# A change to a kernel

A Trainium2 kernel in raw Bass. Each change is traced through the code before it is run; then its result is given, and at the end why.

## The inputs

From the reference program:

~~~python
kernel_name = 'mk_conv_seq_d2_conv_nchw512_r4_c5bf84'
~~~

The reference program's inputs, by name, type and shape:

~~~text
x: float32 [8, 128, 32, 32]
L0_conv_ln1_g: float32 [128]
L0_conv_ln1_b: float32 [128]
L0_conv_in_w: float32 [384, 128]
L0_conv_in_b: float32 [384]
L0_conv_out_w: float32 [128, 128]
L0_conv_out_b: float32 [128]
L0_conv_ln2_g: float32 [128]
L0_conv_ln2_b: float32 [128]
L0_conv_fc1_w: float32 [256, 128]
L0_conv_fc1_b: float32 [256]
L0_conv_fc2_w: float32 [128, 256]
L0_conv_fc2_b: float32 [128]
L1_conv_wq: float32 [64, 128]
L1_conv_bq: float32 [64]
L1_conv_wk: float32 [64, 128]
L1_conv_bk: float32 [64]
L1_conv_wv: float32 [64, 128]
L1_conv_bv: float32 [64]
L1_conv_wo: float32 [128, 64]
L1_conv_bo: float32 [128]
~~~

## The kernel

This version passes the check below. Parts that the changes do not touch are left out, as marked.

~~~python
from contextlib import ExitStack
import concourse.bass as bass
from concourse import mybir
F32 = mybir.dt.float32
F32R = mybir.dt.float32r
BF16 = mybir.dt.bfloat16
ACT = mybir.ActivationFunctionType
ALU = mybir.AluOpType
AXIS_X = mybir.AxisListType.X
IMAGES, C, SIDE = 8, 128, 32
WIN = 8
KEYS = WIN * WIN
TOKENS = SIDE * SIDE
HALF = TOKENS // 2
WH = HALF // KEYS
PAIRS = WH // 2
HEADS, DH = 8, 16
QUADS = 4
HIDDEN = 256
E = 64
EPS = 1e-5
SCORE_SCALE = DH ** -0.5
VB = DH + 1
Q_, K_, O_, F1_, F2_ = 0, 1, 2, 3, 5
# ... lines 25 to 33 left out
    def half(self, c):
        return Half(self, c)
    def image(self, c, times=1):
        return self.number(times, times * (c + 1))
    def follows(self, c):
        return not isinstance(self.i, int) or self.i + c >= 0
class Half:
    def __init__(self, loop, c):
        self.loop, self.c, self.par = loop, c, c % 2
    def n(self, back=0, times=1):
        return self.loop.number(2 * times, times * (self.c - back + 1))
    def of_parity(self, back=0, times=1):
        return self.loop.number(times, times * ((self.c - back) // 2 + 1))
    def follows(self, back):
        return not isinstance(self.loop.i, int) or 2 * self.loop.i + self.c - back >= 0
def build(nc, x, ln1_g, ln1_b, in_w, in_b, out_w, out_b, ln2_g, ln2_b, fc1_w, fc1_b, fc2_w, fc2_b,
          wq, bq, wk, bk, wv, bv, wo, bo, out):
    ctx = ExitStack()
    with ctx:
        def sb(name, shape, dt=F32):
            return ctx.enter_context(nc.sbuf_tensor(name, shape, dt))
        def sem(name):
            return ctx.enter_context(nc.semaphore(name))
        def sems(name, n):
            return [sem(f"{name}{k}") for k in range(n)]
# ... lines 59 to 68 left out
        wT = sb("wT", [128, 10, C])
# ... lines 70 to 75 left out
        out_b2 = sb("out_b2", [128, 1])
        head_a = sb("head_a", [128, 2])
        ident = sb("ident", [128, 128])
# ... lines 79 to 86 stand in the diff
        xn_tok = sb("xn_tok", [128, 4, C])
        xn = sb("xn", [C, HALF])
        xn_h = sb("xn_h", [C, HALF], F32R)
        xn_l = sb("xn_l", [C, HALF], F32R)
        q_h = sb("q_h", [C, HALF], F32R)
        q_l = sb("q_l", [C, HALF], F32R)
        k_h = sb("k_h", [C, HALF], F32R)
        k_l = sb("k_l", [C, HALF], F32R)
        v_tok = sb("v_tok", [128, PAIRS, C])
        qd_h = sb("qd_h", [C, 2, QUADS, HALF], F32R)
        qd_l = sb("qd_l", [C, 2, QUADS, HALF], F32R)
# ... lines 98 to 104 stand in the diff
        o_tok = sb("o_tok", [128, PAIRS, C])
        o_h = sb("o_h", [C, HALF], F32R)
        o_l = sb("o_l", [C, HALF], F32R)
        y1 = sb("y1", [C, HALF])
        stats2 = sb("stats2", [128, 4, 6])
        mv2 = sb("mv2", [128, 4, 2])
        rstd2 = sb("rstd2", [128, 4])
        yn_tok = sb("yn_tok", [128, 4, C])
        yn_h = sb("yn_h", [C, HALF], F32R)
        yn_l = sb("yn_l", [C, HALF], F32R)
# ... lines 115 to 117 left out
        y2 = sb("y2", [C, HALF])
        y2_h = sb("y2_h", [C, 2, HALF], F32R)
        y2_l = sb("y2_l", [C, 2, HALF], F32R)
        kv_tok = sb("kv_tok", [128, 2, 4, 2 * E])
# ... lines 122 to 126 left out
        d_col = sb("d_col", [C, 1])
        out_sb = sb("out_sb", [C, 2, HALF])
        def bank(name, dt=F32):
            return ctx.enter_context(nc.psum_tensor(name, [128, 512], dt))
        p_score = bank("p_score")
        p_scoreT = bank("p_scoreT")
        p_attn = bank("p_attn")
        p_a = [bank("p_a0"), bank("p_a1")]
        p_c = [bank("p_c0"), bank("p_c1")]
        p_d = bank("p_d")
        w_dma = sem("w_dma")
        const_set, ident_set, const_ready = sem("const_set"), sem("ident_set"), sem("const_ready")
        wT_ready, wT_kept, bias_ready, bias_kept = sem("wT_ready"), sem("wT_kept"), sem("bias_ready"), sem("bias_kept")
# ... lines 140 to 146 stand in the diff
        q_ready, q_high, q_low, k_ready, k_high, k_low = (
# ... lines 148 to 154 stand in the diff
        oT_ready, o_high, o_low, proj_ready, y1_ready = (
            sem("oT_ready"), sem("o_high"), sem("o_low"), sem("proj_ready"), sem("y1_ready"))
        yT_ready, ln2_stats, ln2_mv, ln2_var, ln2_rstd, yn_tok_set = (
            sem("yT_ready"), sem("ln2_stats"), sem("ln2_mv"), sem("ln2_var"), sem("ln2_rstd"), sem("yn_tok_set"))
        ynT_ready, yn_high, yn_low = sem("ynT_ready"), sem("yn_high"), sem("yn_low")
        fc1_ready, hid_high, hid_full, hid_low = sems("fc1_ready", 2), sems("hid_high", 2), sems("hid_full", 2), sems("hid_low", 2)
        fc2_ready, y2_ready, y2_high, y2_low = sem("fc2_ready"), sem("y2_ready"), sem("y2_high"), sem("y2_low")
        kv_ready, kv_kept = sem("kv_ready"), sem("kv_kept")
        kvT_ready, kvT_kept, bT_ready, bT_kept = sem("kvT_ready"), sem("kvT_kept"), sem("bT_ready"), sem("bT_kept")
        mT_ready, mT_kept, m_high, m_low, d_kept = sem("mT_ready"), sem("mT_kept"), sem("m_high"), sem("m_low"), sem("d_kept")
        fin_ready, fin_kept = sems("fin_ready", 2), sems("fin_kept", 2)
        out_dma = sems("out_dma", 2)
        pool_waits, pe_waits, dve_waits = sem("pool_waits"), sem("pe_waits"), sem("dve_waits")
# ... lines 168 to 173 stand in the diff
            step_even(first, more=True, c=False)
            step_odd(first, more=True, d=False)
            with eng.Fori(1, IMAGES - 1) as i:
                body = Loop(eng, i)
                step_even(body, more=True, c=True)
                step_odd(body, more=True, d=True)
# ... lines 180 to 184 left out
        def _(sp):
            def load(dst, src):
                sp.dma_start(dst, src).then_inc(w_dma, 16)
            def column(v, n=1):
                return v.rearrange("(n p) -> p n", n=n)
            x_rows = x.rearrange("b c (h row) win -> b h c (row win)", h=2)
# ... lines 191 to 199 stand in the diff
            load(in_w_rows[:], in_w.rearrange("(n p) c -> p n c", n=3))
            load(out_w_rows[:], out_w)
# ... lines 202 to 207 left out
            with nc.allow_non_contiguous_dma(reason="biases and gains, one element per partition"):
# ... lines 209 to 211 left out
                             (FC2B, fc2_b), (BO, bo)):
                    load(col(k), column(v))
# ... lines 214 to 219 stand in the diff
                    sp.wait_ge(scoreT_ready[PAIRS - 1], h.n(2))
                for j in range(QUADS):
                    head_pair = slice(32 * j, 32 * j + 32)
                    sp.dma_start(qd_h[head_pair, h.par, j, :].bitcast(F32), q_h[head_pair, :].bitcast(F32)).then_inc(q_dma, 16)
                sp.wait_ge(q_low, h.n())
# ... lines 225 to 227 left out
            def spread_v(h):
# ... lines 229 to 232 left out
                for a in range(2):
                    for win in range(2):
                        sp.dma_start(slot[64 * a:64 * a + 64, :, win, a, 0:KEYS],
                                     v_tok[64 * win:64 * win + 64, :, 64 * a:64 * a + 64]).then_inc(v_dma, 16)
            def store(loop, c):
                for half in range(2):
                    dst = out.rearrange("b c (h row) win -> b h c (row win)", h=2)[loop.number(1, c), half]
# ... lines 240 to 258 stand in the diff
            def epilogue(loop):
                store(loop, 0)
                for half in range(2):
                    sp.wait_ge(out_dma[half], 16 * IMAGES)
            images(sp, prologue, step_even, step_odd, epilogue)
        @block.gpsimd
        def _(pool):
            pool.memset(ident[:], 0.0).then_inc(ident_set, 1)
            pool.wait_ge(ident_set, 1)
            pool.affine_select(out=ident[:], in_=ident[:], compare_op=ALU.not_equal, fill=1.0, base=0,
                               pattern=[[-1, 128]], channel_multiplier=1).then_inc(ident_set, 1)
            pool.wait_ge(ident_set, 2)
            pool.tensor_scalar(neg_ident[:], ident[:], -1.0, None, ALU.mult).then_inc(const_ready, 1)
# ... lines 272 to 294 stand in the diff
                    pool.wait_ge(read, h.n(1))
                waited()
# ... lines 297 to 335 stand in the diff
                rstd(h, mv1, ln1_mv, ln1_var, rstd1, ln1_rstd, xn_tok_set)
# ... lines 337 to 378 stand in the diff
            def three_passes(dst, blocks, moving):
                passes = [(weight, moving_part) for (b_h, b_l), (m_h, m_l) in zip(blocks, moving)
                          for weight, moving_part in ((b_h, m_h), (b_h, m_l), (b_l, m_h))]
                for k, (weight, moving_part) in enumerate(passes):
                    last = pe.matmul(dst, weight, moving_part, start=k == 0, stop=k == len(passes) - 1)
                return last
            def weights(b):
                return wh[:, b, :], wl[:, b, :]
            def load_weights():
# ... lines 388 to 392 left out
                for k, weight in enumerate(blocks):
                    pe.transpose(banks[k // 4][:, C * (k % 4):C * (k % 4) + C], weight, ident[:])
                pe.transpose(p_attn[0:E, C:2 * C], wo_rows[:], ident[:]).then_inc(wT_ready, 1)
                pe.wait_ge(wT_kept, 1)
                for k, (b, v) in enumerate(((0, B1), (1, B1), (2, B1), (4, B2), (5, B2))):
                    last = pe.matmul(p_d[:, k:k + 1], wT[:, b, :], col(v), start=True, stop=True)
                last.then_inc(bias_ready, 1)
# ... lines 400 to 410 stand in the diff
                if h.follows(1):
                    pe.wait_ge(k_high, h.n(1))
                if h.follows(1):
                    pe.wait_ge(k_low, h.n(1))
                for t in range(4):
                    last = pe.transpose(p_a[1][:, C * t:C * t + C], xn_tok[:, t, :], ident[:])
                last.then_inc(xnT_ready, 1)
            def a_q(h):
                pe.wait_ge(xn_high, h.n())
                pe.wait_ge(xn_low, h.n())
                three_passes(p_a[0][:], [weights(Q_)], [(xn_h[:], xn_l[:])]).then_inc(q_ready, 1)
            def a_k(h):
                pe.wait_ge(xn_full, h.n())
                three_passes(p_a[1][:], [weights(K_)], [(xn_h[:], xn_l[:])]).then_inc(k_ready, 1)
            def a_v(h):
                pe.wait_ge(q_high, h.n())
                pe.wait_ge(q_low, h.n())
                for p in range(PAIRS):
                    last = pe.matmul(p_a[0][:, C * p:C * p + C], xn[:, C * p:C * p + C], wv_cols[:],
                                     start=True, stop=True)
                last.then_inc(v_ready, 1)
# ... lines 432 to 462 left out
            def b_attn(h, p):
# ... lines 464 to 470 left out
                for win in range(2):
                    for j in range(QUADS):
                        last = pe.matmul(p_attn[64 * win:64 * win + 64, 2 * VB * j:2 * VB * (j + 1)],
                                         probs[:, p % 2, win, j, :],
                                         vd[:, h.par, 2 * p + win, :, :, j].rearrange("row a d -> row (a d)"),
                                         start=True, stop=True)
                last.then_inc(attn_ready[p], 1)
# ... lines 478 to 502 stand in the diff
                pe.wait_ge(yn_low, h.n())
                three_passes(p_c[t][:], [weights(F1_ + t)], [(yn_h[:], yn_l[:])]).then_inc(fc1_ready[t], 1)
            def c_fc2(h):
                pe.wait_ge(hid_high[0], h.n())
                pe.wait_ge(hid_low[0], h.n())
                pe.wait_ge(hid_high[1], h.n())
                pe.wait_ge(hid_low[1], h.n())
                three_passes(p_c[0][:], [weights(F2_), weights(F2_ + 1)],
                             [(hid_h[:, t], hid_l[:, t]) for t in range(2)]).then_inc(fc2_ready, 1)
# ... lines 512 to 518 stand in the diff
                pe.wait_ge(kv_kept, loop.number(2, 2 * c + 2))
                if loop.follows(c - 1):
                    pe.wait_ge(fin_kept[1], loop.image(c - 1))
                for n in range(8):
                    tile = kv_tok[:, n // 4, n % 4]
                    last = pe.matmul(p_d[0:E, 0:E], tile[:, E:2 * E], tile[:, 0:E], start=n == 0, stop=n == 7)
# ... lines 525 to 542 left out
            def prologue(loop):
# ... lines 544 to 547 left out
                a_back(a)
                pe.wait_ge(w_ready, 1)
# ... lines 550 to 610 stand in the diff
                c_fc1(c, 0)
                c_fc1(c, 1)
                c_fc2(c)
                c_kv(c)
# ... lines 615 to 621 left out
        def _(act):
            def a_xn(h):
                act.wait_ge(xnT_ready, h.n())
                if h.follows(1):
# ... lines 626 to 633 stand in the diff
                    act.wait_ge(q_dma, h.n(1, times=16 * 2 * QUADS))
                act.activation(q_h[:], p_a[0][:], ACT.Identity, bias=qkv_b[:, 0:1]).then_inc(q_high, 1)
            def a_k(h):
                act.wait_ge(k_ready, h.n())
                if h.follows(1):
                    act.wait_ge(kd_ready, h.n(1))
                act.activation(k_h[:], p_a[1][:], ACT.Identity, bias=qkv_b[:, 1:2]).then_inc(k_high, 1)
            def a_v(h):
                act.wait_ge(v_ready, h.n())
                if h.follows(1):
                    act.wait_ge(v_dma, h.n(1, times=16 * 4))
                act.activation(v_tok[:], p_a[0][:], ACT.Copy).then_inc(v_kept, 1)
            def b_exp(h, p):
                act.wait_ge(scoreT_ready[p], h.n())
                if p < 2:
                    if h.follows(1):
                        act.wait_ge(attn_ready[p + 2], h.n(1))
                else:
# ... lines 652 to 667 stand in the diff
                    act.wait_ge(fc2_ready, h.n(1))
                if h.follows(1):
                    act.wait_ge(hid_low[t], h.n(1))
                act.activation(hid_h[:, t], p_c[t][:], ACT.Silu, bias=fc1_b2[:, t:t + 1]).then_inc(hid_high[t], 1)
                act.activation(hid[:, t], p_c[t][:], ACT.Silu, bias=fc1_b2[:, t:t + 1]).then_inc(hid_full[t], 1)
            def d_out(loop, c, half):
# ... lines 674 to 683 stand in the diff
                a_xn(a)
# ... lines 685 to 724 stand in the diff
        @block.vector
        def _(dve):
# ... lines 727 to 759 left out
            def statistics(h, src, ready, stats, stats_set, mv, mv_set, read):
# ... lines 761 to 768 left out
                for t in range(4):
                    last = dve.bn_aggr(mv[:, t, :], stats[:, t, :])
                last.then_inc(mv_set, 1)
            def normalise(h, dst, src, mv, rstd, rstd_set, done, read):
                dve.wait_ge(rstd_set, h.n())
                if h.follows(1):
                    dve.wait_ge(read, h.n(1))
                for t in range(4):
                    last = dve.tensor_scalar(dst[:, t, :], src[:, C * t:C * t + C], mv[:, t, 0:1], rstd[:, t:t + 1],
                                             ALU.subtract, ALU.mult)
                last.then_inc(done, 1)
            def a_stats(h):
                statistics(h, p_a[0], xT_ready, stats1, ln1_stats, mv1, ln1_mv, xn_tok_set)
            def a_norm(h):
                normalise(h, xn_tok, p_a[0], mv1, rstd1, ln1_rstd, xn_tok_set, xnT_ready)
            def a_xn(h):
# ... lines 785 to 791 stand in the diff
                    dve.wait_ge(q_dma, h.n(1, times=16 * 2 * QUADS))
                dve.scalar_tensor_tensor(q_l[:], p_a[0][:], qkv_b[:, 0:1], q_h[:].bitcast(F32),
                                         ALU.add, ALU.subtract).then_inc(q_low, 1)
            def a_k(h):
                dve.wait_ge(k_high, h.n())
                if h.follows(1):
# ... lines 798 to 811 stand in the diff
                if p == 0:
                    if h.follows(1):
                        dve.wait_ge(oT_ready, h.n(1))
                heads = p_attn[:, 0:HEADS * VB].rearrange("row (h d) -> row h d", h=HEADS)
                dve.reciprocal(inv_sum[:], heads[:, :, DH]).then_inc(inv_ready[p], 1)
                dve.wait_ge(inv_ready[p], h.n())
                dve.tensor_tensor(o_tok[:, p, :].rearrange("row (h d) -> row h d", h=HEADS), heads[:, :, 0:DH],
                                  inv_sum[:].unsqueeze(2).to_broadcast([128, HEADS, DH]), ALU.mult
                                  ).then_inc(o_tok_ready[p], 1)
            def c_o(h):
# ... lines 822 to 839 stand in the diff
                    dve.wait_ge(y2_low, h.n(1))
                dve.wait_ge(y1_ready, h.n())
                dve.scalar_tensor_tensor(y2[:], p_c[0][:], col(FC2B), y1[:], ALU.add, ALU.add).then_inc(y2_ready, 1)
            def c_kv(h):
# ... lines 844 to 850 stand in the diff
                dve.tensor_scalar(kvT[:], p_d[0:E, 0:E], 1.0 / TOKENS, None, ALU.mult).then_inc(kvT_kept, 1)
            def d_bT(loop, c):
                dve.wait_ge(bT_ready, loop.image(c))
                dve.tensor_copy(bT[:], p_d[0:E, 0:C]).then_inc(bT_kept, 1)
            def d_mT(loop, c):
# ... lines 856 to 865 left out
                dve.tensor_tensor(m_l[:], mT[:], m_h[:].bitcast(F32), ALU.subtract).then_inc(m_low, 1)
            def prologue(loop):
                a = loop.half(0)
                a_stats(a)
                load_weights()
# ... lines 871 to 923 stand in the diff
                c_yn(c)
                c_y2(c)
                c_kv(c)
# ... lines 927 to 947 left out
~~~

## The check

Each version is built for the chip and then run in the instruction-level simulator with its race detector on. The run must end, and the outputs must be finite and agree with the reference within bounds. A version can fail by a data race, a semaphore race, a deadlock, NaN or inf, wrong values, a read of memory that it has not written, or a refusal by the build. The simulator fills memory that was never written with NaN and refuses most reads of bytes that still belong to an earlier tile.

## Change 1, to the kernel above

~~~diff
--- before.py
+++ after.py
@@ -79,8 +79,7 @@
         neg_ident = sb("neg_ident", [128, 128], BF16)
         minus_half = sb("minus_half", [128, 4])
         x_in = sb("x_in", [C, 2, HALF])
-        x_win = sb("x_win", [C, HALF])
-        x_res = sb("x_res", [C, 2, HALF])
+        x_keep = sb("x_keep", [C, 2, HALF])
         stats1 = sb("stats1", [128, 4, 6])
         mv1 = sb("mv1", [128, 4, 2])
         rstd1 = sb("rstd1", [128, 4])
@@ -98,7 +97,7 @@
         kd_h = sb("kd_h", [C, 2, WH, 2, KEYS], F32R)
         kd_l = sb("kd_l", [C, 2, WH, 2, KEYS], F32R)
         vd = sb("vd", [128, 2, WH, 2, VB, QUADS])
-        row_max = sb("row_max", [128, HEADS])
+        row_max = sb("row_max", [128, 2, HEADS])
         max_wide = sb("max_wide", [128, 2, HEADS, KEYS], BF16)
         probs = sb("probs", [128, 2, 2, QUADS, KEYS])
         inv_sum = sb("inv_sum", [128, HEADS])
@@ -140,7 +139,7 @@
         ob_ready, ob_kept, w_scaled, w_high, w_ready = (
             sem("ob_ready"), sem("ob_kept"), sem("w_scaled"), sem("w_high"), sem("w_ready"))
         x_dma = sems("x_dma", 2)
-        x_win_set, x_res_set = sem("x_win_set"), sem("x_res_set")
+        keep_dma = sems("keep_dma", 2)
         xT_ready, ln1_stats, ln1_mv, ln1_var, ln1_rstd, xn_tok_set = (
             sem("xT_ready"), sem("ln1_stats"), sem("ln1_mv"), sem("ln1_var"), sem("ln1_rstd"), sem("xn_tok_set"))
         xnT_ready, xn_high, xn_low, xn_full = sem("xnT_ready"), sem("xn_high"), sem("xn_low"), sem("xn_full")
@@ -148,7 +147,7 @@
             sem("q_ready"), sem("q_high"), sem("q_low"), sem("k_ready"), sem("k_high"), sem("k_low"))
         v_ready, v_kept = sem("v_ready"), sem("v_kept")
         q_dma, v_dma = sem("q_dma"), sem("v_dma")
-        kd_ready = sem("kd_ready")
+        kd_high, kd_ready = sem("kd_high"), sem("kd_ready")
         score_ready, max_ready, max_wide_ready = sems("score_ready", 4), sems("max_ready", 4), sems("max_wide_ready", 4)
         scoreT_ready, probs_ready = sems("scoreT_ready", 4), sems("probs_ready", 4)
         attn_ready, inv_ready, o_tok_ready = sems("attn_ready", 4), sems("inv_ready", 4), sems("o_tok_ready", 4)
@@ -168,6 +167,10 @@
         W_LOADS = 20
         def col(k, n=1, rows=128):
             return cols[0:rows, k:k + n]
+        def in_windows(half, v):
+            return half.rearrange("p (v win row c) -> p v win row c", v=2, win=4, row=WIN)[:, v]
+        def in_rows(half, v):
+            return half.rearrange("p (v row win c) -> p v win row c", v=2, row=WIN, win=4)[:, v]
         def images(eng, prologue, step_even, step_odd, epilogue):
             prologue(Loop(eng, 0))
             first, last = Loop(eng, 0), Loop(eng, IMAGES - 1)
@@ -191,9 +194,9 @@
             def load_x(h):
                 src = x_rows[h.loop.number(1, h.c // 2), h.par]
                 if h.follows(2):
-                    sp.wait_ge(x_win_set, h.n(2))
+                    sp.wait_ge(xT_ready, h.n(2))
                 if h.follows(2):
-                    sp.wait_ge(x_res_set, h.n(2))
+                    sp.wait_ge(keep_dma[h.par], h.of_parity(2, times=16))
                 sp.dma_start(x_in[:, h.par, :], src).then_inc(x_dma[h.par], 16)
             first = Loop(sp, 0)
             load_x(first.half(0))
@@ -214,6 +217,11 @@
                 load(col(BQ, rows=E), column(bq))
             load(kv_bias[:, 0:E], bass.AP(bk.tensor, 0, [[0, 128], [1, E]]))
             load(kv_bias[:, E:2 * E], bass.AP(bv.tensor, 0, [[0, 128], [1, E]]))
+            def keep_x(h):
+                sp.wait_ge(x_dma[h.par], h.of_parity(times=16))
+                if h.follows(2):
+                    sp.wait_ge(y1_ready, h.n(2))
+                sp.dma_start(x_keep[:, h.par, :], x_in[:, h.par, :]).then_inc(keep_dma[h.par], 16)
             def spread_q(h):
                 sp.wait_ge(q_high, h.n())
                 if h.follows(2):
@@ -240,19 +248,22 @@
                     sp.wait_ge(fin_kept[half], loop.image(c))
                     sp.dma_start(dst, out_sb[:, half, :]).then_inc(out_dma[half], 16)
             def prologue(loop):
+                load_x(loop.half(1))
                 sp.wait_ge(const_set, 7)
+                keep_x(loop.half(0))
                 spread_q(loop.half(0))
                 spread_v(loop.half(0))
-                load_x(loop.half(1))
             def step_even(loop, more, c):
                 if more:
                     load_x(loop.half(2))
                 spread_q(loop.half(1))
+                keep_x(loop.half(1))
                 spread_v(loop.half(1))
             def step_odd(loop, more, d):
                 if more:
                     load_x(loop.half(3))
                     spread_q(loop.half(2))
+                    keep_x(loop.half(2))
                     spread_v(loop.half(2))
                 if d:
                     store(loop, -1)
@@ -272,23 +283,6 @@
             pool.memset(minus_half[:], -0.5).then_inc(const_ready, 1)
             def waited():
                 pool.sem_inc(pool_waits, 1)
-            def windows(h):
-                return x_in[:, h.par, :].rearrange("p (v row win c) -> p v win row c", v=2, row=WIN, win=4)
-            def order(h):
-                pool.wait_ge(x_dma[h.par], h.of_parity(times=16))
-                if h.follows(1):
-                    pool.wait_ge(xT_ready, h.n(1))
-                waited()
-                dst = x_win[:].rearrange("p (v win row c) -> p v win row c", v=2, win=4, row=WIN)
-                pool.tensor_copy(dst[:, 0], windows(h)[:, 0])
-                pool.tensor_copy(dst[:, 1], windows(h)[:, 1]).then_inc(x_win_set, 1)
-            def residual(h):
-                if h.follows(2):
-                    pool.wait_ge(y1_ready, h.n(2))
-                waited()
-                dst = x_res[:, h.par, :].rearrange("p (v win row c) -> p v win row c", v=2, win=4, row=WIN)
-                pool.tensor_scalar(dst[:, 0], windows(h)[:, 0], out_b2[:, 0:1], None, ALU.add)
-                pool.tensor_scalar(dst[:, 1], windows(h)[:, 1], out_b2[:, 0:1], None, ALU.add).then_inc(x_res_set, 1)
             def rstd(h, mv, mv_set, var_set, out_, out_set, read):
                 pool.wait_ge(mv_set, h.n())
                 if h.follows(1):
@@ -297,39 +291,13 @@
                 pool.tensor_scalar(out_[:], mv[:, :, 1], EPS, None, ALU.add).then_inc(var_set, 1)
                 pool.wait_ge(var_set, h.n())
                 pool.tensor_tensor(out_[:], out_[:], minus_half[:], ALU.pow).then_inc(out_set, 1)
-            def spread_k(h):
-                if h.follows(2):
-                    pool.wait_ge(scoreT_ready[PAIRS - 1], h.n(2))
-                for src, dst, ready in ((k_h, kd_h, k_high), (k_l, kd_l, k_low)):
-                    pool.wait_ge(ready, h.n())
-                    waited()
-                    for a in range(2):
-                        last = pool.tensor_scalar(dst[:, h.par, :, a, :],
-                                                  src[:].bitcast(F32).rearrange("p (win k) -> p win k", k=KEYS),
-                                                  head_a[:, a:a + 1], None, ALU.mult)
-                last.then_inc(kd_ready, 1)
-            def widen(h, p):
-                pool.wait_ge(max_ready[p], h.n())
-                if p < 2:
-                    if h.follows(1):
-                        pool.wait_ge(scoreT_ready[p + 2], h.n(1))
-                else:
-                    pool.wait_ge(scoreT_ready[p - 2], h.n())
-                waited()
-                pool.tensor_copy(max_wide[:, p % 2], row_max[:].unsqueeze(2).to_broadcast([128, HEADS, KEYS])
-                                 ).then_inc(max_wide_ready[p], 1)
             def hidden_low(h, t):
                 pool.wait_ge(hid_high[t], h.n())
                 pool.wait_ge(hid_full[t], h.n())
                 if h.follows(1):
                     pool.wait_ge(fc2_ready, h.n(1))
                 pool.tensor_tensor(hid_l[:, t], hid[:, t], hid_h[:, t].bitcast(F32), ALU.subtract).then_inc(hid_low[t], 1)
-            def y2_split(h):
-                pool.wait_ge(y2_ready, h.n())
-                if h.follows(2):
-                    pool.wait_ge(fin_ready[h.par], h.of_parity(2))
-                waited()
-                pool.tensor_copy(y2_h[:, h.par], y2[:]).then_inc(y2_high, 1)
+            def y2_low_part(h):
                 pool.wait_ge(y2_high, h.n())
                 pool.tensor_tensor(y2_l[:, h.par], y2[:], y2_h[:, h.par].bitcast(F32), ALU.subtract).then_inc(y2_low, 1)
             def rstd1_of(h):
@@ -337,42 +305,28 @@
             def rstd2_of(h):
                 rstd(h, mv2, ln2_mv, ln2_var, rstd2, ln2_rstd, yn_tok_set)
             def prologue(loop):
-                a = loop.half(0)
-                order(a)
-                rstd1_of(a)
-                pool.wait_ge(ob_kept, 1)
-                residual(a)
-                spread_k(a)
-            def step(loop, b, with_a, with_c):
-                a, c = loop.half(b.c + 1), loop.half(b.c - 1)
-                if with_a:
-                    order(a)
-                widen(b, 0)
+                rstd1_of(loop.half(0))
+            def step(loop, b, with_a, with_c, with_tail):
+                a, c, tail = loop.half(b.c + 1), loop.half(b.c - 1), loop.half(b.c - 2)
                 if with_a:
                     rstd1_of(a)
-                widen(b, 1)
-                if with_a:
-                    residual(a)
+                if with_tail:
+                    y2_low_part(tail)
                 if with_c:
                     rstd2_of(c)
-                widen(b, 2)
-                if with_a:
-                    spread_k(a)
-                widen(b, 3)
-                if with_c:
                     hidden_low(c, 0)
                     hidden_low(c, 1)
-                    y2_split(c)
             def step_even(loop, more, c):
-                step(loop, loop.half(0), True, c)
+                step(loop, loop.half(0), True, c, c)
             def step_odd(loop, more, d):
-                step(loop, loop.half(1), more, True)
+                step(loop, loop.half(1), more, True, d)
             def epilogue(loop):
                 c = loop.half(1)
+                y2_low_part(loop.half(0))
                 rstd2_of(c)
                 hidden_low(c, 0)
                 hidden_low(c, 1)
-                y2_split(c)
+                y2_low_part(c)
             images(pool, prologue, step_even, step_odd, epilogue)
         @block.tensor
         def _(pe):
@@ -400,11 +354,11 @@
                 pe.wait_ge(bias_kept, 1)
                 pe.matmul(p_d[:, 8:9], wT[:, 3, :], qkv_b[:, 2:3], start=True, stop=True).then_inc(ob_ready, 1)
             def a_transpose(h):
-                pe.wait_ge(x_win_set, h.n())
+                pe.wait_ge(x_dma[h.par], h.of_parity(times=16))
                 if h.follows(1):
                     pe.wait_ge(v_kept, h.n(1))
                 for t in range(4):
-                    last = pe.transpose(p_a[0][:, C * t:C * t + C], x_win[:, C * t:C * t + C], ident[:])
+                    last = pe.transpose(p_a[0][:, C * t:C * t + C], x_in[:, h.par, C * t:C * t + C], ident[:])
                 last.then_inc(xT_ready, 1)
             def a_back(h):
                 pe.wait_ge(xn_tok_set, h.n())
@@ -478,25 +432,27 @@
             def c_transpose(h):
                 pe.wait_ge(o_tok_ready[PAIRS - 1], h.n())
                 if h.follows(1):
-                    pe.wait_ge(y2_ready, h.n(1))
+                    pe.wait_ge(hid_high[1], h.n(1))
+                if h.follows(1):
+                    pe.wait_ge(hid_full[1], h.n(1))
                 for p in range(PAIRS):
-                    last = pe.transpose(p_c[0][:, C * p:C * p + C], o_tok[:, p, :], ident[:])
+                    last = pe.transpose(p_c[1][:, C * p:C * p + C], o_tok[:, p, :], ident[:])
                 last.then_inc(oT_ready, 1)
             def c_project(h):
                 pe.wait_ge(o_high, h.n())
                 pe.wait_ge(o_low, h.n())
                 if h.follows(1):
                     pe.wait_ge(kv_kept, h.n(1))
-                three_passes(p_c[1][:], [weights(O_)], [(o_h[:], o_l[:])]).then_inc(proj_ready, 1)
+                three_passes(p_c[0][:], [weights(O_)], [(o_h[:], o_l[:])]).then_inc(proj_ready, 1)
             def c_yT(h):
                 pe.wait_ge(y1_ready, h.n())
                 for t in range(4):
-                    last = pe.transpose(p_c[0][:, C * t:C * t + C], y1[:, C * t:C * t + C], ident[:])
+                    last = pe.transpose(p_c[1][:, C * t:C * t + C], y1[:, C * t:C * t + C], ident[:])
                 last.then_inc(yT_ready, 1)
             def c_back(h):
                 pe.wait_ge(yn_tok_set, h.n())
                 for t in range(4):
-                    last = pe.transpose(p_c[1][:, C * t:C * t + C], yn_tok[:, t, :], ident[:])
+                    last = pe.transpose(p_c[0][:, C * t:C * t + C], yn_tok[:, t, :], ident[:])
                 last.then_inc(ynT_ready, 1)
             def c_fc1(h, t):
                 pe.wait_ge(yn_high, h.n())
@@ -512,7 +468,7 @@
             def c_kv(h):
                 pe.wait_ge(y2_ready, h.n())
                 for t in range(4):
-                    last = pe.matmul(p_c[1][:, C * t:C * t + C], y2[:, C * t:C * t + C], wT[:, 8, :],
+                    last = pe.matmul(p_c[0][:, C * t:C * t + C], y2[:, C * t:C * t + C], wT[:, 8, :],
                                      start=True, stop=True)
                 last.then_inc(kv_ready, 1)
             def d_kvT(loop, c):
@@ -550,61 +506,64 @@
                 a_q(a)
                 a_k(a)
                 a_v(a)
-            def step(loop, b, with_a, with_c, with_d):
-                a, c = loop.half(b.c + 1), loop.half(b.c - 1)
+            def step(loop, b, with_a, with_c, with_tail, with_d):
+                a, c, tail = loop.half(b.c + 1), loop.half(b.c - 1), loop.half(b.c - 2)
                 b_score(b, 0)
                 if with_a:
                     a_transpose(a)
+                b_score(b, 1)
+                if with_tail:
+                    c_fc2(tail)
+                b_scoreT(b, 0)
+                b_score(b, 2)
                 if with_c:
                     c_transpose(c)
+                b_attn(b, 0)
+                if with_tail:
+                    c_kv(tail)
+                if with_a:
+                    a_back(a)
+                b_scoreT(b, 1)
+                b_score(b, 3)
+                if with_c:
+                    c_project(c)
+                b_attn(b, 1)
+                if with_a:
+                    a_q(a)
                 if with_d:
                     d_kvT(loop, -1)
-                b_scoreT(b, 0)
-                b_score(b, 1)
-                if with_c:
-                    c_project(c)
+                if with_c:
+                    c_yT(c)
+                b_scoreT(b, 2)
+                if with_a:
+                    a_k(a)
                 if with_d:
                     d_bT(loop, -1)
-                if with_a:
-                    a_back(a)
-                b_attn(b, 0)
-                b_scoreT(b, 1)
-                b_score(b, 2)
-                if with_c:
-                    c_yT(c)
-                if with_a:
-                    a_q(a)
+                b_attn(b, 2)
+                if with_a:
+                    a_v(a)
                 if with_d:
                     d_mT(loop, -1)
-                b_attn(b, 1)
-                if with_a:
-                    a_k(a)
-                b_scoreT(b, 2)
-                b_score(b, 3)
-                if with_a:
-                    a_v(a)
                 if with_c:
                     c_back(c)
+                b_scoreT(b, 3)
                 if with_d:
                     d_final(loop, -1, 0)
-                b_attn(b, 2)
-                b_scoreT(b, 3)
                 if with_c:
                     c_fc1(c, 0)
                     c_fc1(c, 1)
+                b_attn(b, 3)
                 if with_d:
                     d_final(loop, -1, 1)
-                b_attn(b, 3)
-                if with_c:
-                    c_fc2(c)
-                    c_kv(c)
             def step_even(loop, more, c):
-                step(loop, loop.half(0), True, c, False)
+                step(loop, loop.half(0), True, c, c, False)
             def step_odd(loop, more, d):
-                step(loop, loop.half(1), more, True, d)
+                step(loop, loop.half(1), more, True, d, d)
             def epilogue(loop):
                 c = loop.half(1)
+                c_fc2(loop.half(0))
                 c_transpose(c)
+                c_kv(loop.half(0))
                 c_project(c)
                 c_yT(c)
                 c_back(c)
@@ -626,8 +585,10 @@
                     act.wait_ge(q_ready, h.n(1))
                 if h.follows(1):
                     act.wait_ge(v_ready, h.n(1))
-                act.activation(xn_h[:], p_a[1][:], ACT.Copy).then_inc(xn_high, 1)
-                act.activation(xn[:], p_a[1][:], ACT.Copy).then_inc(xn_full, 1)
+                for dst, done in ((xn_h, xn_high), (xn, xn_full)):
+                    for v in range(2):
+                        last = act.activation(in_windows(dst[:], v), in_rows(p_a[1][:], v), ACT.Copy)
+                    last.then_inc(done, 1)
             def a_q(h):
                 act.wait_ge(q_ready, h.n())
                 if h.follows(1):
@@ -652,16 +613,30 @@
                     act.wait_ge(attn_ready[p - 2], h.n())
                 act.activation(probs[:, p % 2], p_scoreT[:].rearrange("row (win j q) -> row win j q", win=2, j=QUADS),
                                ACT.Exp, scale=SCORE_SCALE).then_inc(probs_ready[p], 1)
+            def b_widen(h, p):
+                act.wait_ge(max_ready[p], h.n())
+                if p < 2:
+                    if h.follows(1):
+                        act.wait_ge(scoreT_ready[p + 2], h.n(1))
+                else:
+                    act.wait_ge(scoreT_ready[p - 2], h.n())
+                act.activation(max_wide[:, p % 2], row_max[:, p % 2].unsqueeze(2).to_broadcast([128, HEADS, KEYS]),
+                               ACT.Copy).then_inc(max_wide_ready[p], 1)
+            def c_y2(h):
+                act.wait_ge(y2_ready, h.n())
+                if h.follows(2):
+                    act.wait_ge(fin_ready[h.par], h.of_parity(2))
+                act.activation(y2_h[:, h.par], y2[:], ACT.Copy).then_inc(y2_high, 1)
             def c_o(h):
                 act.wait_ge(oT_ready, h.n())
                 if h.follows(1):
                     act.wait_ge(proj_ready, h.n(1))
-                act.activation(o_h[:], p_c[0][:], ACT.Copy).then_inc(o_high, 1)
+                act.activation(o_h[:], p_c[1][:], ACT.Copy).then_inc(o_high, 1)
             def c_yn(h):
                 act.wait_ge(ynT_ready, h.n())
                 if h.follows(1):
                     act.wait_ge(fc1_ready[1], h.n(1))
-                act.activation(yn_h[:], p_c[1][:], ACT.Copy).then_inc(yn_high, 1)
+                act.activation(yn_h[:], p_c[0][:], ACT.Copy).then_inc(yn_high, 1)
             def c_silu(h, t):
                 act.wait_ge(fc1_ready[t], h.n())
                 if h.follows(1):
@@ -674,10 +649,10 @@
                 act.wait_ge(fin_ready[half], loop.image(c))
                 if loop.follows(c - 1):
                     act.wait_ge(out_dma[half], loop.image(c - 1, times=16))
-                src = p_d[:].rearrange("p (v win row c) -> p v win row c", v=2, win=4, row=WIN)
-                dst = out_sb[:, half, :].rearrange("p (v row win c) -> p v win row c", v=2, row=WIN, win=4)
-                act.activation(dst[:, 0], src[:, 0], ACT.Identity, bias=d_col[:, 0:1])
-                act.activation(dst[:, 1], src[:, 1], ACT.Identity, bias=d_col[:, 0:1]).then_inc(fin_kept[half], 1)
+                for v in range(2):
+                    last = act.activation(in_rows(out_sb[:, half, :], v), in_windows(p_d[:], v), ACT.Identity,
+                                          bias=d_col[:, 0:1])
+                last.then_inc(fin_kept[half], 1)
             def prologue(loop):
                 a = loop.half(0)
                 act.wait_ge(bias_kept, 1)
@@ -685,40 +660,48 @@
                 a_q(a)
                 a_k(a)
                 a_v(a)
-            def step(loop, b, with_a, with_c, with_d):
-                a, c = loop.half(b.c + 1), loop.half(b.c - 1)
+            def step(loop, b, with_a, with_c, with_tail, with_d):
+                a, c, tail = loop.half(b.c + 1), loop.half(b.c - 1), loop.half(b.c - 2)
+                b_widen(b, 0)
+                b_widen(b, 1)
+                if with_tail:
+                    c_y2(tail)
+                b_exp(b, 0)
+                b_widen(b, 2)
                 if with_c:
                     c_o(c)
-                b_exp(b, 0)
                 if with_a:
                     a_xn(a)
                 b_exp(b, 1)
+                b_widen(b, 3)
                 if with_a:
                     a_q(a)
+                b_exp(b, 2)
+                if with_a:
                     a_k(a)
-                b_exp(b, 2)
-                if with_a:
                     a_v(a)
                 if with_c:
                     c_yn(c)
+                b_exp(b, 3)
                 if with_d:
                     d_out(loop, -1, 0)
-                b_exp(b, 3)
                 if with_c:
                     c_silu(c, 0)
                     c_silu(c, 1)
                 if with_d:
                     d_out(loop, -1, 1)
             def step_even(loop, more, c):
-                step(loop, loop.half(0), True, c, False)
+                step(loop, loop.half(0), True, c, c, False)
             def step_odd(loop, more, d):
-                step(loop, loop.half(1), more, True, d)
+                step(loop, loop.half(1), more, True, d, d)
             def epilogue(loop):
                 c = loop.half(1)
+                c_y2(loop.half(0))
                 c_o(c)
                 c_yn(c)
                 c_silu(c, 0)
                 c_silu(c, 1)
+                c_y2(c)
                 d_out(loop, 0, 0)
                 d_out(loop, 0, 1)
             images(act, prologue, step_even, step_odd, epilogue)
@@ -785,7 +768,10 @@
                 dve.wait_ge(xn_full, h.n())
                 if h.follows(1):
                     dve.wait_ge(k_ready, h.n(1))
-                dve.tensor_tensor(xn_l[:], p_a[1][:], xn_h[:].bitcast(F32), ALU.subtract).then_inc(xn_low, 1)
+                for v in range(2):
+                    last = dve.tensor_tensor(in_windows(xn_l[:], v), in_rows(p_a[1][:], v),
+                                             in_windows(xn_h[:].bitcast(F32), v), ALU.subtract)
+                last.then_inc(xn_low, 1)
             def a_q(h):
                 dve.wait_ge(q_high, h.n())
                 if h.follows(1):
@@ -798,14 +784,27 @@
                     dve.wait_ge(kd_ready, h.n(1))
                 dve.scalar_tensor_tensor(k_l[:], p_a[1][:], qkv_b[:, 1:2], k_h[:].bitcast(F32),
                                          ALU.add, ALU.subtract).then_inc(k_low, 1)
+            def a_spread_k(h, src, dst, ready, done):
+                if h.follows(2):
+                    dve.wait_ge(scoreT_ready[PAIRS - 1], h.n(2))
+                dve.wait_ge(ready, h.n())
+                for a in range(2):
+                    last = dve.tensor_scalar(dst[:, h.par, :, a, :],
+                                             src[:].bitcast(F32).rearrange("p (win k) -> p win k", k=KEYS),
+                                             head_a[:, a:a + 1], None, ALU.mult)
+                last.then_inc(done, 1)
+            def a_k_blocks(h):
+                a_spread_k(h, k_h, kd_h, k_high, kd_high)
+                a_k(h)
+                a_spread_k(h, k_l, kd_l, k_low, kd_ready)
             def b_max(h, p):
                 dve.wait_ge(score_ready[p], h.n())
-                if p == 0:
+                if p < 2:
                     if h.follows(1):
-                        dve.wait_ge(max_wide_ready[PAIRS - 1], h.n(1))
+                        dve.wait_ge(max_wide_ready[p + 2], h.n(1))
                 else:
-                    dve.wait_ge(max_wide_ready[p - 1], h.n())
-                dve.tensor_reduce(row_max[:], p_score[:].rearrange("row (h k) -> row h k", h=HEADS), AXIS_X, ALU.max
+                    dve.wait_ge(max_wide_ready[p - 2], h.n())
+                dve.tensor_reduce(row_max[:, p % 2], p_score[:].rearrange("row (h k) -> row h k", h=HEADS), AXIS_X, ALU.max
                                   ).then_inc(max_ready[p], 1)
             def b_norm(h, p):
                 dve.wait_ge(attn_ready[p], h.n())
@@ -822,18 +821,21 @@
                 dve.wait_ge(o_high, h.n())
                 if h.follows(1):
                     dve.wait_ge(proj_ready, h.n(1))
-                dve.tensor_tensor(o_l[:], p_c[0][:], o_h[:].bitcast(F32), ALU.subtract).then_inc(o_low, 1)
+                dve.tensor_tensor(o_l[:], p_c[1][:], o_h[:].bitcast(F32), ALU.subtract).then_inc(o_low, 1)
             def c_y1(h):
                 dve.wait_ge(proj_ready, h.n())
-                dve.wait_ge(x_res_set, h.n())
-                dve.tensor_tensor(y1[:], p_c[1][:], x_res[:, h.par, :], ALU.add).then_inc(y1_ready, 1)
+                dve.wait_ge(keep_dma[h.par], h.of_parity(times=16))
+                for v in range(2):
+                    last = dve.scalar_tensor_tensor(in_windows(y1[:], v), in_windows(p_c[0][:], v), out_b2[:, 0:1],
+                                                    in_rows(x_keep[:, h.par, :], v), ALU.add, ALU.add)
+                last.then_inc(y1_ready, 1)
             def c_stats(h):
-                statistics(h, p_c[0], yT_ready, stats2, ln2_stats, mv2, ln2_mv, yn_tok_set)
+                statistics(h, p_c[1], yT_ready, stats2, ln2_stats, mv2, ln2_mv, yn_tok_set)
             def c_norm(h):
-                normalise(h, yn_tok, p_c[0], mv2, rstd2, ln2_rstd, yn_tok_set, ynT_ready)
+                normalise(h, yn_tok, p_c[1], mv2, rstd2, ln2_rstd, yn_tok_set, ynT_ready)
             def c_yn(h):
                 dve.wait_ge(yn_high, h.n())
-                dve.tensor_tensor(yn_l[:], p_c[1][:], yn_h[:].bitcast(F32), ALU.subtract).then_inc(yn_low, 1)
+                dve.tensor_tensor(yn_l[:], p_c[0][:], yn_h[:].bitcast(F32), ALU.subtract).then_inc(yn_low, 1)
             def c_y2(h):
                 dve.wait_ge(fc2_ready, h.n())
                 if h.follows(1):
@@ -844,7 +846,7 @@
                 dve.wait_ge(kv_ready, h.n())
                 if h.follows(2):
                     dve.wait_ge(kvT_ready, h.of_parity(2))
-                dve.tensor_tensor(kv_tok[:, h.par], p_c[1][:].rearrange("row (t e) -> row t e", t=4),
+                dve.tensor_tensor(kv_tok[:, h.par], p_c[0][:].rearrange("row (t e) -> row t e", t=4),
                                   kv_bias[:].unsqueeze(1).to_broadcast([128, 4, 2 * E]), ALU.add).then_inc(kv_kept, 1)
             def d_kvT(loop, c):
                 dve.wait_ge(kvT_ready, loop.image(c))
@@ -871,53 +873,56 @@
                 a_norm(a)
                 a_xn(a)
                 a_q(a)
-                a_k(a)
-            def step(loop, b, with_a, with_c, with_d):
-                a, c = loop.half(b.c + 1), loop.half(b.c - 1)
+                a_k_blocks(a)
+            def step(loop, b, with_a, with_c, with_tail, with_d):
+                a, c, tail = loop.half(b.c + 1), loop.half(b.c - 1), loop.half(b.c - 2)
                 b_max(b, 0)
                 if with_a:
                     a_stats(a)
+                b_max(b, 1)
+                if with_tail:
+                    c_y2(tail)
+                if with_a:
+                    a_norm(a)
+                b_max(b, 2)
                 if with_c:
                     c_o(c)
+                b_norm(b, 0)
+                if with_tail:
+                    c_kv(tail)
+                if with_a:
+                    a_xn(a)
+                b_max(b, 3)
+                if with_c:
+                    c_y1(c)
+                b_norm(b, 1)
+                if with_a:
+                    a_q(a)
                 if with_d:
                     d_kvT(loop, -1)
-                b_max(b, 1)
-                if with_c:
-                    c_y1(c)
-                if with_a:
-                    a_norm(a)
+                if with_c:
+                    c_stats(c)
+                if with_a:
+                    a_k_blocks(a)
                 if with_d:
                     d_bT(loop, -1)
-                b_norm(b, 0)
-                if with_a:
-                    a_xn(a)
-                b_max(b, 2)
-                if with_c:
-                    c_stats(c)
-                if with_a:
-                    a_q(a)
+                if with_c:
+                    c_norm(c)
+                b_norm(b, 2)
                 if with_d:
                     d_mT(loop, -1)
-                b_norm(b, 1)
-                if with_c:
-                    c_norm(c)
-                if with_a:
-                    a_k(a)
-                b_max(b, 3)
                 if with_c:
                     c_yn(c)
-                b_norm(b, 2)
                 b_norm(b, 3)
-                if with_c:
-                    c_y2(c)
-                    c_kv(c)
             def step_even(loop, more, c):
-                step(loop, loop.half(0), True, c, False)
+                step(loop, loop.half(0), True, c, c, False)
             def step_odd(loop, more, d):
-                step(loop, loop.half(1), more, True, d)
+                step(loop, loop.half(1), more, True, d, d)
             def epilogue(loop):
                 c = loop.half(1)
+                c_y2(loop.half(0))
                 c_o(c)
+                c_kv(loop.half(0))
                 c_y1(c)
                 c_stats(c)
                 c_norm(c)
~~~

### Trace

1. The diff, in order.
- Buffers: `x_win` is dropped and `x_res` becomes `x_keep`. `row_max` gains a slot dimension.
- Semaphores: `x_win_set` and `x_res_set` go; `keep_dma` x2 and `kd_high` come.
- Views: `in_windows` and `in_rows`.
- SP: `load_x` waits change, `keep_x` is new, and `load_x(half(1))` moves earlier.
- Pool: `order`, `residual`, `spread_k`, `widen` and the y2 high copy leave.
- PE: transposes read `x_in`. `p_c[0]` and `p_c[1]` swap roles up to fc1, kv moves to `p_c[0]`, and fc2/kv run one step later (`tail`).
- ACT: the permuted `xn` write, `b_widen` and `c_y2` are added.
- DVE: permuted `xn_l`, `a_spread_k`, two-slot `b_max`, `c_y1` with `out_b2`, and the new order.

2. Layout. Does the window permutation still land? The four transposes take row-ordered tokens. LayerNorm is per token, so order is free there. `in_rows` reads (v row win c) as (win row c), and `in_windows` writes (v win row c) with the same 4x8x8 shape. `xn_h`, `xn` and `xn_l` agree. `c_y1` adds window-ordered `p_c[0]` to `in_rows(x_keep)`. Values match the old `x_res` path, with the bias added once.

3. Operand legality. After `[:, v]` each view has a partition and three free dims, within the 4-D tensor layout that the Trainium skill gives (SBUF page), and `s3s3d3_tt` names three 3-D patterns. `c_y1` has one PSUM tensor and one SBUF tensor; the PSUM page allows one PSUM tensor input. The ACT broadcast copy writes bf16 to SBUF, not PSUM. No new Pool operand is in PSUM. SP moves SBUF to SBUF.

4. Does `x_in` get overwritten too early? `load_x(h)` waits `xT_ready` for h-2 and `keep_dma[h.par]` at `of_parity(2, times=16)`. For h=2 these are 1 and 16. Both readers, PE and the keep DMA, are covered. PE itself waits `x_dma[par]` at 16 for h=0 and 1, and at 32 for h=2. The next increment of that semaphore follows `xT_ready`, so a PE wait cannot be met by a mixture of loads.

5. `x_keep`. `keep_x(2)` waits `y1_ready>=1`, the read by `c_y1(0)`, then writes slot 0. `c_y1(2)` waits `keep_dma[0]>=32`. The increment for half 4 needs `y1_ready>=3`, after that wait. Both hazards close.

6. Can SP block in a cycle? Body i=3, even: `load_x(8)` needs transpose 6 (step 5) and keep 6 (previous odd step). `spread_q(7)` needs q of step 6. `keep_x(7)` needs `y1_ready>=6`, that is `c_y1(5)`, which DVE issues before `a_q(7)`; it needs keep 5, issued long before. Nothing waits on a later SP item.

7. Bank `p_c[1]` for half c: oT, read by `c_o` on both engines; then yT; then fc1[1]. `c_transpose(h)` waits `hid_high[1]` and `hid_full[1]` for h-1, both Silu reads. `c_yT` follows `c_project`, which waited `o_high` and `o_low`. fc1[1] follows `yn_tok_set`, the last read of yT. Every overwrite has a wait.

8. Bank `p_c[0]`: `c_project(c)` waits `kv_kept` for tail. `c_back` waits `yn_tok_set`, which follows `y1_ready`. fc1[0] waits yn_low, printed, and yn_high. `c_fc2` waits `hid_high[0]` and `hid_low[0]`; Pool raised the latter only after `hid_full[0]`. `c_kv` waits `y2_ready`. Delayed fc2(tail) and `c_transpose(c)` use different banks, so their overlap is harmless.

9. `y1` and `y2` with the delay. Does `c_y1(c)` overwrite `y1` while `c_y2(tail)` reads it? Between them DVE runs `c_kv(tail)`, waiting `kv_ready`, which PE raises after `y2_ready`. This orders the pair, in the epilogue as well (`c_y2, c_o, c_kv, c_y1`). `c_y2(h)` waits `y2_low` for h-1, and the earlier `kv_ready` wait covers PE's read of `y2`.

10. `y2_low_part` lost its fin and `y2_ready` waits. ACT's `c_y2` waits both before raising `y2_high`, and Pool waits that. Tail indices at i=1: c=-2 gives `of_parity(2)` = i-1 = 0, and c=-1 also gives 0, so no negative count. Image i-1's second half is tail of step 2i+1, and PE runs `c_kv(tail)` before `d_kvT`, whose wait is 2i.

11. Coverage: b=0 no c, b=1 c=0 without tail, b=2 c=1 tail=0, b=15 c=14 tail=13, epilogue tail 14 and c=15. Each of the 16 halves has one fc2, y2, kv and low part on the engines concerned.

12. Deadlock walk through a full step. PE score 0, transpose a, score 1 need max 0. ACT widen 0 and 1 need max 1, behind `a_stats`, served by the transpose. fc2(tail) has its inputs from the previous step. scoreT 0 needs widen 0; exp 0 follows. DVE norm(a) needs Pool rstd1, the first Pool item. max 2 then feeds widen 2, ACT `c_o`, DVE `c_o`, norm 0. kv(tail) precedes project. a_xn, max 3, widen 3 and ACT a_q run forward. DVE spread k needs ACT `a_k` behind exp 2; PE scoreT 2 precedes its `a_k`. PE d_bT needs only kvT, already kept. c_norm precedes norm 2, and PE `c_back` precedes scoreT 3, matching ACT `c_yn` before exp 3. `d_final(1)` follows attn 3; ACT `d_out(0)` is before the Silus. No cycle on printed lines.

13. `row_max` and `max_wide`: b_max p=0,1 waits `max_wide_ready[p+2]` of h-1, and p=2,3 waits [p-2]. Widen retains its scoreT waits. Both slots are guarded.

14. `kd`: DVE waits `scoreT_ready[3]` of h-2. `k_l` is read after `k_low`; ACT rewrites `k_h` only after `kd_ready` of h-1. `kd_high` has no waiter, but `kd_ready` is later on the same FIFO engine.

15. `head_a` and `out_b2` are now read by DVE; `ob_kept` lost its Pool wait. Their writers lie in left-out lines. The Pool setup prints neither. The first reads come after cross-engine chains: `k_high` for `head_a`, and a whole score step for `out_b2`. No printed line opens a gap.

16. Forecast. The riskiest new access is PE writing oT into `p_c[1]` while fc2(tail) is pending; the two `hid` waits on index 1 close it. Residual doubt sits with the left-out writers and the builder's acceptance of three-dim strided scalar_tensor_tensor. The version should pass.

Verdict before the run: it passes the check (chance of passing: 83 in 100).

### Result

The version was refused by the build.

~~~text
AssertionError: scalar_tensor_tensor: in1 lowers to [[1024, 128], [8, 4], [32, 8], [1, 8]], which has 3 free dimensions of more than one element; the compiler back end takes at most two besides the partition dimension (contiguous dimensions merge: slice or rearrange the operand so that they do, or issue one scalar_tensor_tensor per outer index) (the compiler back end: "ScalarTensorTensor instruction requires 2D or 3D inputs")
  line 178, in images: step_odd(first, more=True, d=False)
  line 920, in step_odd: step(loop, loop.half(1), more, True, d, d)
  line 897, in step: c_y1(c)
  line 829, in c_y1: last = dve.scalar_tensor_tensor(in_windows(y1[:], v), in_windows(p_c[0][:], v), out_b2[:, 0:1],
~~~

## Trying a fix

The message refuses `in1` of the `scalar_tensor_tensor` in `c_y1`: besides the partition pair [1024, 128] it has three free dimensions, [8, 4], [32, 8], [1, 8], and two are allowed. They are win, row and c of `in_rows(x_keep[:, h.par, :], v)`. Stepping win moves 8 elements, row 32 and c 1, so no neighbours merge. The `in_windows` views have steps 64, 8, 1 and merge. The change replaced a plain add with this form. Step 16 named the doubt; step 3 argued from the general layout and another instruction's pattern. A repair must fix win as well as v, leaving row and c; the bias and window order stay. The other printed `scalar_tensor_tensor` calls use flat operands. The `tensor_tensor` of `a_xn`, in the prologue, was already accepted.

~~~diff
--- before.py
+++ after.py
@@ -827,6 +827,8 @@
                 dve.wait_ge(keep_dma[h.par], h.of_parity(times=16))
                 for v in range(2):
-                    last = dve.scalar_tensor_tensor(in_windows(y1[:], v), in_windows(p_c[0][:], v), out_b2[:, 0:1],
-                                                    in_rows(x_keep[:, h.par, :], v), ALU.add, ALU.add)
+                    for win in range(4):
+                        last = dve.scalar_tensor_tensor(in_windows(y1[:], v)[:, win], in_windows(p_c[0][:], v)[:, win],
+                                                        out_b2[:, 0:1], in_rows(x_keep[:, h.par, :], v)[:, win],
+                                                        ALU.add, ALU.add)
                 last.then_inc(y1_ready, 1)
             def c_stats(h):
~~~

Each call now reads `x_keep` as [32, 8], [1, 8] and the other tensors as 64 adjacent elements. Eight calls cover 512 tokens once, and `y1_ready` still rises once, on the last. No wait or count changes. The refusal stopped the build before any simulation, so a race in the delayed tail, or one on `out_b2` or `head_a`, whose writers are left out, could still show. The traced chains make that unlikely. Chance of passing: 82 in 100.

The patched version passed the check.

The run confirms that an `in1` with two free dimensions builds and that the per-window form meets every bound of the check; it was not run on a chip. The patch cures the fault for the check. Waits, the copy through `x_keep` and the permuted views all stay. What it gives up is instruction count: `c_y1` issues eight instructions a half instead of two. The fix said that a repair must fix `win` as well as `v`, which is too strict. Fixing `row` instead would leave `win` and `c`, which merge in the `in_rows` view and are two free dimensions in the `in_windows` views, so that form keeps within the limit as well. No other printed place needs the same mend.

## Why change 1 failed

The rule that decides the case is the build's: an operand of `scalar_tensor_tensor` may keep at most two free dimensions of more than one element after contiguous ones merge. Before the change, `c_y1` was a flat `tensor_tensor`, and the reordering was done by the Pool `residual`, a `tensor_scalar` whose source view has the same three free dimensions and builds. The limit thus belongs to the instruction, not to the view.

On a chip. The build refuses this version, so no program exists and nothing reaches a chip.

The trace in hindsight. Step 3 went wrong. It counted "a partition and three free dims" and closed with the general 4-D layout of the SBUF page, as if every opcode carried four dimensions per operand. In the same sentence it cited `s3s3d3_tt` as three 3-D patterns. The step did not show that `scalar_tensor_tensor` uses that layout, or whether its three dimensions count the partition, so the citation settled nothing for `c_y1`; the `tensor_tensor` for `xn_l`, kept in the patched version, builds with the three free dimensions of `in_rows`. Writing out the merged steps for each operand would have singled out `c_y1` as the only `scalar_tensor_tensor` given an `in_rows` view; the other users are `activation` and `tensor_tensor`. Step 16 named "three-dim strided scalar_tensor_tensor" as residual doubt, yet the forecast passed it and called the oT write into `p_c[1]` the riskiest access. The patched version keeps that bank swap and passes. The recounts in steps 6 and 10 agree with the code.

To carry over. When a change gives a permuted view to a different instruction, write each operand's steps and counts after merging contiguous dimensions, and test them against that instruction's own limit: here `scalar_tensor_tensor` takes two free dimensions, while `tensor_scalar` built with three.
